# A change to a kernel

A Trainium2 kernel in raw Bass. Each change is traced through the code before it is run; then its result is given, and at the end why.

## The inputs

The reference program's inputs, by name, type and shape:

~~~text
L0_attn_x: float32 [4, 512, 128]
L0_attn_w_qkv: float32 [384, 128]
L0_attn_b_qkv: float32 [384]
L0_attn_w_out: float32 [128, 128]
L0_attn_b_out: float32 [128]
L0_ffn_Wg: float32 [128, 8]
L0_ffn_W1: float32 [8, 128, 256]
L0_ffn_b1: float32 [8, 256]
L0_ffn_W2: float32 [8, 256, 128]
L0_ffn_b2: float32 [8, 128]
L0_c: float32 [4, 128]
L0_wmod: float32 [128, 768]
L1_attn_Wq: float32 [128, 128]
L1_attn_Wk: float32 [128, 128]
L1_attn_Wv: float32 [128, 128]
L1_attn_Wo: float32 [128, 128]
L1_attn_bo: float32 [128]
L1_attn_betas: float32 [1, 4, 1, 1]
L1_attn_mem: float32 [4, 32, 32]
L1_attn_z: float32 [4, 32, 1]
L1_ffn_Wqkv: float32 [6, 128, 3072]
L1_ffn_q_scale: float32 [6, 64]
L1_ffn_k_scale: float32 [6, 64]
L1_ffn_Wo: float32 [6, 1024, 128]
L1_ffn_ln_g: float32 [6, 128]
L1_ffn_ln_b: float32 [6, 128]
L1_ffn_W1: float32 [6, 128, 682]
L1_ffn_b1: float32 [6, 682]
L1_ffn_W2: float32 [6, 341, 128]
L1_ffn_b2: float32 [6, 128]
L1_c: float32 [4, 128]
L1_wmod: float32 [128, 768]
~~~

## The kernel

This version passes the check below. Parts that the changes do not touch are left out, as marked.

~~~python
import math
from contextlib import ExitStack
import numpy as np
import concourse.bass as bass
from concourse import mybir
F32 = mybir.dt.float32
F32R = mybir.dt.float32r
BF16 = mybir.dt.bfloat16
ALU = mybir.AluOpType
ACT = mybir.ActivationFunctionType
AX = mybir.AxisListType
P = 128
# ... lines 13 to 20 left out
DEPTH, HL, DL, WIN = 6, 16, 64, 32
INNER = HL * DL
PAIRS = HL // 2
# ... lines 24 to 27 left out
G = P // GW
# ... lines 29 to 31 left out
def shape_constants():
# ... lines 33 to 39 left out
    i = (p % WIN)[:, None]
    j = np.arange(2 * WIN)[None, :]
    ok = (i <= j) & (j <= i + WIN)
    first = ok & ~((p[:, None] < WIN) & (j < WIN))
    wmask = np.stack([np.where(ok, 0.0, BIG), np.where(first, 0.0, BIG)], 1).astype(f)
    half = np.arange(0, DL, 2, dtype=f)
    inv_freq = f(1.0) / f(10000.0) ** (half / f(DL))
# ... lines 47 to 49 left out
    base = (half + f(0.4 * DL)) / f(1.4 * DL)
    power = (t - S // 2) / f(WIN // 2)
    sc = base[None, :] ** power[:, None]
    sc = np.concatenate([sc, sc], -1)
    sign = np.where(np.arange(DL) < DL // 2, -1.0, 1.0).astype(f)
# ... lines 55 to 57 left out
    rot = rot.reshape(4, T, P, DL).transpose(2, 0, 1, 3).astype(f)
# ... lines 59 to 63 left out
class Chain:
    def __init__(self, eng, sem, base=0):
        self.eng, self.sem, self.base, self.n = eng, sem, base, 0
    def do(self, ins):
        self.mark(ins)
        self.settle()
    def mark(self, ins):
        ins.then_inc(self.sem, 1)
# ... lines 72 to 80 left out
def build(nc, ins, out):
    ctx = ExitStack()
    with ctx:
        def sb(name, shape, dt=F32):
            return ctx.enter_context(nc.sbuf_tensor(name, shape, dt))
        def here():
            return (nc.sbuf_base + 31) // 32 * 32
        def sem(name):
            return ctx.enter_context(nc.semaphore(name))
# ... lines 90 to 94 left out
        wmask = sb("wmask", [P, 2, 2 * WIN])
        rot = sb("rot", [P, 4, T, DL])
# ... lines 97 to 122 left out
        wo = sb("wo", [P, PAIRS, P])
# ... lines 124 to 126 left out
        qks = sb("qks", [P, 2, DEPTH + 1, DL])
        lcol = sb("lcol", [P, DEPTH, 9])
        rtab = sb("rtab", [P, 4, T, DL])
# ... lines 130 to 183 left out
        setup.at = pt_at
# ... lines 185 to 221 left out
        kT = a.take(PAIRS, WIN + S)
        Tm = a.take(HL, 2 * WIN)
        E0 = a.take(HL, 2 * WIN)
# ... lines 225 to 227 left out
        PT = a.take(PAIRS, P)
# ... lines 229 to 231 left out
        V2 = slab[:, 0:G * INNER].rearrange("p (b w f) -> p b w f", b=2, w=G)
        Ex = (E0, slab[:, G * INNER:(G + 1) * INNER].rearrange("p (h k) -> p h k", k=2 * WIN))
# ... lines 234 to 238 left out
        oo = ctx.enter_context(nc.psum_tensor("oo", [P, 2, S], F32))
# ... lines 240 to 242 left out
        AUX = oo[:, 1]
# ... lines 244 to 247 left out
        ld_q, ld_k, ld_v, ld_wo, ld_ff = sem("ld_q"), sem("ld_k"), sem("ld_v"), sem("ld_wo"), sem("ld_ff")
# ... lines 249 to 299 left out
        NORM_AT = {n_: i for i, n_ in enumerate(NORMS)}
        ENTERED = {n_: i for i, n_ in enumerate(n_ for n_ in NORMS if n_[0] != "A")}
        NORM_BANKS = {n_: (sc[:, 1], oo[:, 1]) for n_ in NORMS}
        for b_ in range(B):
            NORM_BANKS["A", b_] = (None, AUX)
            NORM_BANKS["D", b_] = (oo[:, 0], oo[:, 1])
# ... lines 306 to 308 left out
        NORM_BANKS["C", 3] = (oo[:, 0], oo[:, 1])
        LN_COLS = {"A": (CA, SA), "B": (CB, SB), "C": (6 + CA, 6 + SA), "D": (6 + CB, 6 + SB)}
        FFB = (oo, tr, oo)
        WOB = (sc[:, 0], oo[:, 1])
        LD_W = (ld_q, ld_k, ld_v)
        LNB_BANKS = (oo[:, 0], tr[:, 0])
        def wait(eng, s_, v_):
            if v_ > 0:
                eng.wait_ge(s_, v_)
        block = ctx.enter_context(nc.Block())
        N_CONST = []
        NB = DEPTH * B
        NTILE = NB * T
        class Slot:
            def __init__(self, l, b, t):
                self.l, self.b, self.t = l, b, t
                self.n = l * B + b
                self.g = self.n * T + t
                self.later = l > 0
                self.m1 = self.n - 1 if self.n >= 1 else None
                self.m2 = self.n - 2 if self.n >= 2 else None
                self.y0, self.y1 = b * S, (b - 1) % B * S
                self.ahead = None if b == B - 1 and l == DEPTH - 1 else (b + 1) % B * S
        def run_slots(slot):
            for l in range(DEPTH):
                for b in range(B):
                    for t in range(T):
                        slot(Slot(l, b, t))
        TX, TA, TZ, MY, MZ = NTILE - 3, NTILE - 2, NTILE - 1, NB - 2, NB - 1
        LAST_FF = {MY: (pj, tr, pj), MZ: (pj, sc, oo)}
        LAST_DOWN = {MY: tr[:, 0], MZ: tr[:, 1]}
        LAST_TURN = (sc[:, 1], sc[:, 0], tr[:, 0], pj[:, 0])
        @block.sync
        def _(sp):
            def load(dst, src, late=0):
                sp.dma_start(dst, src, allow_slow_non_contiguous=True).then_inc((ld_const, ld_mid, ld_late)[late], 16)
                N_CONST.append(late)
            x_v = ins["L0_attn_x"].rearrange("b (t p) k -> b p t k", p=P)
            def load_x(b):
                sp.dma_start(rows(b), x_v[b]).then_inc(ld_x[b], 16)
            load(ident[:, :], ins["ident"])
            load_x(0)
            for k in range(2):
                load(cT[:, k, :], ins[f"L{k}_c"].rearrange("b k -> k b"))
            for k in range(2):
                load(wmod[:, k, :], ins[f"L{k}_wmod"])
            load(wnat[:, 0:3, :], ins["L0_attn_w_qkv"].rearrange("(a n) k -> n a k", a=3))
            for k, n in enumerate(("L0_attn_w_out", "L1_attn_Wq", "L1_attn_Wk", "L1_attn_Wv", "L1_attn_Wo")):
                load(wnat[:, 3 + k, :], ins[n])
            load(beta[:, 0, :], ins["L1_attn_betas"].rearrange("a h b c -> (a h b c)").partition_broadcast(P))
            sp.wait_ge(zeroed, 1)
            for j in range(2):
                for c in range(3):
                    load(bst[c * GW:(c + 1) * GW, 0, j, :],
                         ins["L0_attn_b_qkv"][j * P:(j + 1) * P].rearrange("(g r) -> r g", g=G), 1)
            load(bv[:, :], ins["L0_attn_b_qkv"][2 * P:3 * P].partition_broadcast(P), 1)
            load(bout[:, 0:1], ins["L0_attn_b_out"].unsqueeze(1), 1)
            load(bout[:, 1:2], ins["L1_attn_bo"].unsqueeze(1), 1)
            load(hm[:, :], ins["hm"], 1)
            load(alibi, ins["alibi"], 1)
            for b in range(1, B):
                load_x(b)
            load(wg[:, :], ins["L0_ffn_Wg"], 2)
            load(mw1, ins["L0_ffn_W1"].rearrange("e k h -> k e h"), 2)
            load(mw2, ins["L0_ffn_W2"].rearrange("e (c k) n -> k e c n", c=2), 2)
            for c in range(2):
                load(mb1[:, :, c], ins["L0_ffn_b1"][:, c * P:(c + 1) * P].rearrange("e k -> k e"), 2)
            load(mb2[:, :], ins["L0_ffn_b2"], 2)
            load(rev[:, :, :], ins["rev"], 2)
            load(causal, ins["causal"], 2)
            sp.wait_ge(zeroed, 3)
            for h in range(H1):
                load(memz[h * D1:(h + 1) * D1, h * D1:(h + 1) * D1], ins["L1_attn_mem"][h], 2)
                load(memz[h * D1:(h + 1) * D1, P + h:P + h + 1], ins["L1_attn_z"][h], 2)
            load(wmask[:, :, :], ins["wmask"], 2)
            load(rot[:, :, :, :], ins["rot"], 2)
            load(qks[:, 0, 0:DEPTH, :], ins["L1_ffn_q_scale"].partition_broadcast(P), 2)
            load(qks[:, 1, 0:DEPTH, :], ins["L1_ffn_k_scale"].partition_broadcast(P), 2)
            for k, n in enumerate(("L1_ffn_ln_g", "L1_ffn_ln_b", "L1_ffn_b2")):
                load(lcol[:, :, k], ins[n].rearrange("l k -> k l"), 2)
            for k, (o, n) in enumerate(CH):
# ... lines 390 to 396 stand in the diff
                             ins["L1_ffn_Wqkv"][l:l + 1, :, k * INNER:(k + 1) * INNER]
# ... lines 398 to 405 stand in the diff
                             ).then_inc(ld_ff, 16)
                for k, (o, n) in enumerate(CH):
                    sp.dma_start(w2[0:n, k, :],
                                 ins["L1_ffn_W2"][l:l + 1, o:o + n, :].rearrange("a k n -> (a k) n")
                                 ).then_inc(ld_ff, 16)
            def windows(g, t):
                sp.wait_ge(v_cp, g * 2 + 2)
                wait(sp, o_mm, g - 1)
                for u in range(2):
                    f = slice(u * S, (u + 1) * S)
                    for w in range(1, G):
                        sp.dma_start(V2[u * DL:(u + 1) * DL, t % 2, w, :],
                                     Vt[(w - 1) * WIN:(w + 1) * WIN, t, f]).then_inc(v2_in[t % 2], 16)
                    sp.dma_start(V2[u * DL + WIN:(u + 1) * DL, t % 2, 0, :], Vt[0:WIN, t, f]
                                 ).then_inc(v2_in[t % 2], 16)
                    if t > 0:
                        sp.dma_start(V2[u * DL:u * DL + WIN, t % 2, 0, :], Vt[P - WIN:P, t - 1, f]
                                     ).then_inc(v2_in[t % 2], 16)
            def slot(s_):
                l, b, t, g = s_.l, s_.b, s_.t, s_.g
                if s_.later and b == 0 and t == 0:
                    qkv_weights(l, 2)
                layer_end = s_.ahead is not None and b == B - 1 and t == T - 1
                if layer_end:
                    qkv_weights(l + 1, 0)
                if g >= 1:
                    windows(g - 1, (t - 1) % T)
                if s_.later and b == 0 and t == 3:
                    wo_weights(l)
                if s_.later and b == 1 and t == 2:
                    ff_weights(l)
                if layer_end:
                    qkv_weights(l + 1, 1)
            def gate_spread(b):
                sp.wait_ge(s_ev, b + 1)
                sp.dma_start(gate_mem[b], sT[0:NE, :]).then_inc(gate_out, 16)
                if b == 0:
                    sp.wait_ge(pv_done, B * H0 // 4)
                if b >= 2:
                    sp.wait_ge(m_sc, (b - 1) * NE)
                sp.wait_ge(gate_out, b * 16 + 16)
                for n in range(TURNED, NE):
                    sp.dma_start(gate_rows[:, b % 2, n - TURNED, :], gate_mem[b, n].partition_broadcast(P)
                                 ).then_inc(gate_in[n], 16)
            for b in range(B):
                gate_spread(b)
            sp.wait_ge(scores, B * H0 * T + 3 * H1 * T)
            for k in range(3):
                sp.dma_start(wqkv[:, k, :], ins["L1_ffn_Wqkv"][0, :, k * INNER:(k + 1) * INNER]
                             ).then_inc(LD_W[k], 16)
            sp.wait_ge(pv_done, B // 2 * 10)
            wo_weights(0)
            ff_weights(0)
            sp.wait_ge(zeroed, 8)
            run_slots(slot)
            windows(TZ, T - 1)
            out_v = out.rearrange("b (t p) k -> b p t k", p=P)
            for b in range(B):
                sp.wait_ge(f_cp, b + 1)
                sp.dma_start(out_v[b], fout[:, b, :].rearrange("p (t k) -> p t k", k=P)).then_inc(st_out, 16)
            sp.wait_ge(st_out, 16 * B)
        n_const, n_mid, n_late = (16 * N_CONST.count(k) for k in range(3))
        def places(k):
            return (H0, H1)[k], k * B * H0, k * B * H0 * T, k * B * H0 // 4
        def made(k, b):
            return (k * B + b) * 2 * G
        @block.tensor
        def _(pe):
            def mm(o, l, r, start=True, stop=True, **k):
                return nc.tensor.matmul(o, l, r, start=start, stop=stop, **k)
            def tp(o, i):
                return nc.tensor.transpose(o, i, ident[0:i.shape[0], 0:i.shape[0]])
            def norm_in(sems, bank, src):
                for t in range(T):
                    last = tp(bank[:, t * P:(t + 1) * P], src[:, t * P:(t + 1) * P])
                last.then_inc(sems[0], 1)
            def norm_back(sems, bank, k):
                pe.wait_ge(sems[3], k + 1)
                for t in range(T):
                    last = tp(bank[:, t * P:(t + 1) * P], xn[:, t, :])
# ... lines 486 to 504 left out
            for k in range(2):
                for j in range(6):
                    last = mm(pj[:, 0, (6 * k + j) * B:(6 * k + j + 1) * B],
# ... lines 508 to 511 left out
            def stack(k, b, i, bank):
                mm(bank, wst[:, k, i % 2, i // 2, :], H(b)).then_inc(st_mm, 1)
            def value_rows(k, b, bank):
                for t in range(T):
                    last = mm(bank[:, t * P:(t + 1) * P], H(b)[:, t * P:(t + 1) * P], wT[:, 4 * k + 2, :])
# ... lines 517 to 525 left out
            def mem_query(b, bank):
                mm(bank, wT[:, 4, :], H(b)).then_inc(qk_mm, 1)
            def memory(b, banks):
                pe.wait_ge(elu_s, b + 1)
                for t in range(T):
                    last = mm(banks[t // 2][:, (t % 2) * (P + H1):(t % 2 + 1) * (P + H1)],
# ... lines 532 to 541 left out
            def out_project(k, b, bank):
                pe.wait_ge(of_ev, k * B + b + 1)
                mm(bank, wT[:, 4 * k + 3, :], OS[b % 2]).then_inc(prj, 1)
            def group_out(k, g):
                gb = places(k)[3]
                pe.wait_ge(o_copied, gb + g + 1)
                for t in range(T):
                    last = tp(oo[:, 0, t * P:(t + 1) * P], OTs[:, t * P:(t + 1) * P])
# ... lines 550 to 560 left out
            def weigh(k, g, i, lo, hi):
                nh = places(k)[0]
                for j in range(lo, hi):
                    for r in range(4):
                        h, q = 4 * g + r, slice(32 * r, 32 * r + 32)
                        last = mm(oo[q, 0, i * P:(i + 1) * P], VH[(h // nh + k) % 2][:, j, h % nh, :],
                                  PTh[:, h % PTR, BLK[i] + j, :], start=(j == 0), stop=(j == i),
                                  skip_group_check=True)
                if j == T - 1:
                    last.then_inc(pv_done, 1)
            def heads(k, h0, h1, each):
                nh, hb, sbs, gb = places(k)
                for h in range(h0, h1 + 2):
# ... lines 574 to 579 left out
                    for i in range(T):
                        if h < h1:
# ... lines 582 to 586 left out
                            mm(SBANK[n % 3][:, 0:(i + 1) * P], q_[:, i * P:(i + 1) * P],
# ... lines 588 to 612 left out
            def first_layer(h):
# ... lines 614 to 616 left out
                if b < B - 1:
# ... lines 618 to 629 left out
                    for f, i in enumerate(FILL.get(r, ())):
# ... lines 631 to 634 left out
                        stack(0, b + 1, i, oo[:, 0] if f else AUX)
                    if r == 12:
                        pe.wait_ge(o_tok, h // 4 - 1)
                        value_rows(0, b + 1, oo[:, 0])
# ... lines 639 to 656 left out
            def logits(b, bank):
                for t in range(T):
                    last = mm(bank[:, t * NE:(t + 1) * NE], H(b)[:, t * P:(t + 1) * P], wg[:, :])
                last.then_inc(lg_mm, 1)
            def up(j):
                b, n = divmod(j, NE)
                for c in range(2):
                    if j >= 1:
                        pe.wait_ge(m_relu, j * 2 - 1 + c)
                    mm(pj[:, c], mw1[:, n, c * P:(c + 1) * P], H(b)).then_inc(m_h, 1)
# ... lines 667 to 676 left out
            def down(j):
                b, n = divmod(j, NE)
                if n == 0:
# ... lines 680 to 684 left out
                    mm(oo[:, 0], mb2[:, :], sT[0:NE, :], stop=False)
                pe.wait_ge(m_sc, j + 1)
                for c in range(2):
                    last = mm(oo[:, 0], mw2[:, n, c, :], hsc[:, j % 2, c, :], start=False,
                              stop=(n == NE - 1 and c == 1))
                last.then_inc(m_y, 1)
            def beside(b, n):
# ... lines 692 to 707 left out
                if b >= 2:
# ... lines 709 to 711 left out
                    if n == 3:
                        memory(b - 2, (sc[:, 1], oo[:, 1]))
# ... lines 714 to 745 left out
            def second_layer():
# ... lines 747 to 769 left out
                out_turn(1, 1, oo[:, 0])
# ... lines 771 to 774 left out
                out_project(1, 1, oo[:, 0])
# ... lines 776 to 784 left out
                    if h == 8:
                        ln_back_("D", 0)
                    if h == 9:
                        pe.wait_ge(x_add, 2 * B + 2)
                        ln_in_("D", 1)
                    if h == 11:
                        pe.wait_ge(y_in, 2)
                        ln_back_("D", 1)
                    if h == 16:
                        pe.wait_ge(y_in, 3)
                        out_turn(1, 2, AUX)
                    if h == 17:
                        out_project(1, 2, AUX)
                heads(1, 8, 16, ending)
                group_out(1, 3)
                for u in range(2):
                    mm(sc[:, u], ident[:, :], YT[:, 0:S])
            def crossing(g, at):
                if (g, at) == (0, 1):
                    out_turn(1, 3, tr[:, 0])
                    pe.wait_ge(x_add, 2 * B + 3)
                    pe.wait_ge(o_tok, B * H0 // 4 + 4)
                    ln_in_("D", 2)
                if (g, at) == (0, 2):
                    out_project(1, 3, tr[:, 1])
                if (g, at) == (1, 1):
                    ln_back_("D", 2)
                    pe.wait_ge(x_add, 2 * B + 4)
                    ln_in_("D", 3)
                if (g, at) == (2, 1):
                    pe.wait_ge(y_in, 4)
                    ln_back_("D", 3)
            normed("A", 0)
            stack_banks(0, 0, 0, 4)
            pe.wait_ge(x_in, 1)
            value_rows(0, 0, sc[:, 0])
            stack_banks(0, 0, 4, 8)
            heads(0, 0, B * H0, into_experts)
            experts()
            second_layer()
            def project(g, t, c):
                if c < 2:
                    wait(pe, v_cp, g * 2 - 1 + c)
                else:
                    pe.wait_ge(rot_ev, g * 4 + c - 1)
                x_, w_ = slice(t * P, (t + 1) * P), slice(c % 2 * S, (c % 2 + 1) * S)
                k = c // 2
                mm(pj[:, c % 2], xs_hi[:, x_], w_hi[k][:, w_], stop=False)
                mm(pj[:, c % 2], xs_hi[:, x_], w_lo[:, k, w_], start=False, stop=False)
                mm(pj[:, c % 2], xs_lo[:, x_], w_hi[k][:, w_], start=False).then_inc(pj_mm, 1)
            def turn(g, t, j):
                pe.wait_ge(qk_rdy, g * 2 + j // 2 + 1)
                for u in range(4):
                    pr = 4 * (j % 2) + u
                    last = tp(tr[:, j % 2, u * P:(u + 1) * P], ra[:, t % 2, j // 2, pr * P:(pr + 1) * P])
                last.then_inc(qk_tr, 1)
            def turn_probs(g, j):
                pe.wait_ge(en_ok, g + 1)
                for u in range(4):
                    pr = 4 * j + u
                    last = tp(tr[:, j, u * P:(u + 1) * P], Ex[g % 2][:, 2 * pr:2 * pr + 2, :])
                last.then_inc(e_tr, 1)
            def window_scores(g, t, i):
                pe.wait_ge(qk_cp, g * 4 + 3 + i)
                if i == 0:
                    pe.wait_ge(masked, g + 1)
                for pr in range(4 * i, 4 * i + 4):
                    for u in range(2):
                        d = slice(u * DL, (u + 1) * DL)
                        for w in range(G):
                            last = mm(sc[w * WIN:(w + 1) * WIN, u, pr * 2 * WIN:(pr + 1) * 2 * WIN],
                                      qT[d, pr, w * WIN:(w + 1) * WIN],
                                      kT[d, pr, t * P + w * WIN:t * P + (w + 2) * WIN],
                                      start=False, stop=True, skip_group_check=True)
                if i == 1:
                    last.then_inc(sc_mm, 1)
            def values(g, i):
                n, t = divmod(g, T)
                if i == 0:
                    pe.wait_ge(pt_cp, g * 2 + 2)
# ... lines 865 to 878 stand in the diff
                o, w = CH[k]
                mm(bank[0:w, 0], w1[:, DI + o:DI + o + w], hB)
                mm(bank[0:w, 1], w1[:, o:o + w], hB).then_inc(w1_mm, 1)
            def slot(s_):
                l, b, t, n, g = s_.l, s_.b, s_.t, s_.n, s_.g
                m1, m2 = s_.m1, s_.m2
                def turn_q():
                    for j in range(2):
                        if g >= 2:
                            pe.wait_ge(qk_cp, (g - 2) * 4 + 3 + j)
                        if t == 1 and m2 is not None and j == 0:
                            pe.wait_ge(lnb_out, m2 + 1)
                        if t == 2 and m2 is not None:
                            pe.wait_ge(ff_ev, m2 * FFC + 2)
                        turn(g - 1, t - 1, j)
                def turn_k():
                    for j in range(2):
                        if g >= 3:
                            pe.wait_ge(pt_cp, (g - 3) * 2 + j + 1)
                        else:
                            pe.wait_ge(qk_cp, (g - 1) * 4 + j + 1)
                        turn(g - 1, t - 1, 2 + j)
                def probs():
                    for j in range(2):
                        pe.wait_ge(qk_cp, (g - 1) * 4 + j + 1)
                        turn_probs(g - 3, j)
                def banks_free():
                    if g == 3:
                        pe.wait_ge(y_in, B + 1)
                    if t == 0 and m2 is not None:
                        pe.wait_ge(lnb_norm, m2 + 1)
                    if t == 1 and m2 is not None:
                        pe.wait_ge(ff_ev, m2 * FFC + 1)
                    if t == 2 and m2 is not None:
                        pe.wait_ge(y_ff, m2 + 2)
                    if t == 3 and m1 is not None:
                        pe.wait_ge(y_att, m1 * 2 + 2)
                def wo_half(m, i):
                    pe.wait_ge(o_cp, (m * T + 2 + 2 * i) * 2)
                    half = slice(i * (S // 2), (i + 1) * (S // 2))
                    for p_ in range(PAIRS):
                        last = mm(WOB[i][:, half], wo[:, p_, :], oT[:, p_, half], start=(p_ == 0),
                                  stop=(p_ == PAIRS - 1))
                    if i == 0:
                        last = mm(sc[:, 0, S // 2:S], w_hi[0][:, 0:P], xs_hi[:, 0:S // 2], start=False,
                                  skip_group_check=True)
                    last.then_inc(wo_mm, 1)
                def ff_down(m):
                    pe.wait_ge(ff_ev, m * FFC + 3)
                    for k, (o, w) in enumerate(CH):
                        last = mm(oo[:, 0], w2[0:w, k, :], fa[0:w, k, :], start=(k == 0), stop=(k == FFC - 1))
                    last.then_inc(w2_mm, 1)
                if b == 0 and t == 0:
                    pe.wait_ge(wl_ok[0], l + 1)
                if t < 2:
                    pe.wait_ge(xs_l, n * 2 + t + 1)
                project(g, t, 0)
                project(g, t, 1)
                if g > 0:
                    crossing(g, 1)
                if t == 1 and m2 is not None:
                    pe.wait_ge(o_cp, (g - 3) * 2)
                    pe.wait_ge(lnb_out, m2 + 1)
                    if b == 2:
                        pe.wait_ge(ld_ff, l * 64 + 64)
                    ff_up(m2, 0, FFB[0])
                if t == 3 and m1 is not None:
                    wo_half(m1, 1)
                if g >= 1:
# ... lines 948 to 954 stand in the diff
                    pe.wait_ge(o_cp, (g - 3) * 2)
                    ff_down(m2)
                if b == 0 and t == 0:
                    pe.wait_ge(wl_ok[1], l + 1)
                project(g, t, 2)
                if g == 0:
                    crossing(g, 1)
                if g >= 3:
                    probs()
                project(g, t, 3)
                crossing(g, 2)
                if g >= 3:
                    banks_free()
                    values(g - 3, 0)
                if g >= 1:
                    turn_k()
                if g >= 3:
                    values(g - 3, 1)
                if t == 0 and m2 is not None:
                    pe.wait_ge(qk_cp, (g - 1) * 4 + 3)
                    norm_back(LNB, LNB_BANKS[1], m2)
                if b == 0 and t == 0:
                    pe.wait_ge(wl_ok[2], l + 1)
                project(g, t, 4)
                if g == 1:
                    pe.wait_ge(zeroed, 10)
                if g >= 1:
                    window_scores(g - 1, (t - 1) % T, 0)
                if t == 1 and m2 is not None:
                    pe.wait_ge(qk_cp, g * 4)
                    ff_up(m2, 1, FFB[1])
                if t == 3 and m1 is not None:
                    pe.wait_ge(xs_f, m1 + 1)
                    pe.wait_ge(o_cp, (g - 2) * 2)
                    norm_in(LNB, LNB_BANKS[0], xsF)
                project(g, t, 5)
                if t == 1 and m2 is not None:
                    pe.wait_ge(o_cp, (g - 2) * 2)
                    pe.wait_ge(ff_ev, m2 * FFC + 1)
                    ff_up(m2, 2, FFB[2])
                if g >= 1:
                    window_scores(g - 1, (t - 1) % T, 1)
            def final(b):
                pe.wait_ge(x_fin, b + 1)
                for t in range(T):
                    last = tp(LAST_TURN[b][:, t * P:(t + 1) * P], fin[:, b, t * P:(t + 1) * P])
                last.then_inc(f_tr, 1)
            def last_out_project(i):
                half = slice(i * (S // 2), (i + 1) * (S // 2))
                for p_ in range(PAIRS):
                    last = mm(WOB[i][:, half], wo[:, p_, :], oT[:, p_, half], start=(p_ == 0),
                              stop=(p_ == PAIRS - 1))
                last.then_inc(wo_mm, 1)
            def last_down(m):
                for k, (o, w) in enumerate(CH):
                    pe.wait_ge(ff_ev, m * FFC + max(k, 1) + 1)
                    last = mm(LAST_DOWN[m], w2[0:w, k, :], fa[0:w, k, :], start=(k == 0), stop=(k == FFC - 1))
                last.then_inc(w2_mm, 1)
            def drain():
                for j in range(2):
                    pe.wait_ge(qk_cp, (TZ - 1) * 4 + 3 + j)
                    turn(TZ, T - 1, j)
                for j in range(2):
                    pe.wait_ge(qk_cp, TZ * 4 + j + 1)
                    turn_probs(TX, j)
                pe.wait_ge(lnb_norm, MY + 1)
                values(TX, 0)
                for j in range(2):
                    pe.wait_ge(pt_cp, TX * 2 + j + 1)
                    turn(TZ, T - 1, 2 + j)
                values(TX, 1)
                pe.wait_ge(qk_cp, TZ * 4 + 3)
                norm_back(LNB, LNB_BANKS[1], MY)
                window_scores(TZ, T - 1, 0)
                window_scores(TZ, T - 1, 1)
                pe.wait_ge(lnb_out, MY + 1)
                for j in range(2):
                    turn_probs(TA, j)
                pe.wait_ge(v_cp, TZ * 2 + 2)
                ff_up(MY, 0, LAST_FF[MY][0])
# ... lines 1035 to 1054 left out
                norm_in(LNB, oo[:, 0], xsF)
# ... lines 1056 to 1066 left out
        def _(ve):
# ... lines 1068 to 1144 left out
            def low(k, b, i, bank):
                g_, j = i // 2, i % 2
                q = slice((j + 1) * GW, (j + 2) * GW)
# ... lines 1148 to 1204 left out
            def group_out(k, g):
# ... lines 1206 to 1208 left out
                s_ = slice(4 * g % (2 * H0), 4 * g % (2 * H0) + 4)
                ve.wait_ge(o_tr, gb + g + 1)
                o = OT(k, b).rearrange("p t (h d) -> p t h d", d=d)[:, :, gl:gl + 4, :]
                i_ = oo[:, 0].rearrange("p (t h d) -> p t h d", t=T, d=PADH)
# ... lines 1213 to 1256 left out
            def first_layer(h):
# ... lines 1258 to 1260 left out
                if b < B - 1:
# ... lines 1262 to 1264 left out
                    for f, i in enumerate(FILL.get(r, ())):
                        low(0, b + 1, i, oo[:, 0] if f else AUX)
                    if r == 12:
                        value_rows(0, b + 1, oo[:, 0])
# ... lines 1269 to 1315 left out
            def add_experts(b):
                ve.wait_ge(m_y, (b + 1) * NE)
                ch.do(v.tensor_scalar(tmp[:, :], oo[:, 0], modT[:, b, GB:GB + 1], None, ALU.mult))
                v.tensor_tensor(X(b), X(b), tmp[:, :], ALU.add).then_inc(x_add, 1)
            def experts():
                for j in range(NE * B):
# ... lines 1322 to 1345 left out
                    if b >= 2:
# ... lines 1347 to 1350 left out
                        if n == 3:
                            memory(b - 2, (sc[:, 1], oo[:, 1]))
# ... lines 1353 to 1369 left out
            def second_layer():
# ... lines 1371 to 1389 left out
                add_out(1, 1, oo[:, 0])
# ... lines 1391 to 1423 left out
            def table_rows(l, dst):
                for k in range(2):
                    qv = qks[:, k, l:l + 1, :]
                    v.tensor_tensor(dst[:, 2 * k], rot[:, 2 * k], qv.broadcast_to([P, T, DL]), ALU.mult)
                    for u in range(2):
                        h_ = slice(u * DL // 2, (u + 1) * DL // 2)
                        o_ = slice((1 - u) * DL // 2, (2 - u) * DL // 2)
                        last = v.tensor_tensor(dst[:, 2 * k + 1, :, h_], rot[:, 2 * k + 1, :, h_],
                                               qks[:, k, l:l + 1, o_].broadcast_to([P, T, DL // 2]),
# ... lines 1433 to 1441 left out
            def rotate(g, t, c):
# ... lines 1443 to 1445 left out
                src = pj[:, c % 2].rearrange("p (h u d) -> p h u d", u=2, d=DL // 2)
                tc_ = rtab[:, 2 * k, t, :].rearrange("p (u d) -> p u d", u=2)
                ts_ = rtab[:, 2 * k + 1, t, :].rearrange("p (u d) -> p u d", u=2)
                wide = [P, PAIRS, 2, DL // 2]
                co = slice(hf * S, (hf + 1) * S)
                v.tensor_tensor(ra[:, t % 2, k, co].rearrange("p (h u d) -> p h u d", u=2, d=DL // 2), src,
                                tc_.unsqueeze(1).broadcast_to(wide), ALU.mult)
                v.tensor_tensor(rb[:, k, co].rearrange("p (h u d) -> p h u d", u=2, d=DL // 2),
                                src[:, :, ::-1, :], ts_.unsqueeze(1).broadcast_to(wide), ALU.mult
                                ).then_inc(rot_ev, 1)
            def lengths(g, c):
                k, hf = c // 2, c % 2
                v.tensor_reduce(ss[:, k, hf * PAIRS:(hf + 1) * PAIRS, 0],
                                sq[:, c % 2].rearrange("p (h d) -> p h d", d=DL), AX.X, ALU.add
# ... lines 1460 to 1464 left out
            def soft1(g):
                ve.wait_ge(sc_mm, g + 1)
                s_v = sc[:, :, :].rearrange("p u (a b) -> p (u a) b", b=2 * WIN)
                v.tensor_reduce(mx, s_v, AX.X, ALU.max).then_inc(mx_ok, 1)
                ve.wait_ge(mx_ok, g + 1)
                v.tensor_tensor(Tm.rearrange("p (a u) b -> p u a b", u=2),
                                sc[:, :, :].rearrange("p u (a b) -> p u a b", b=2 * WIN),
                                mx.rearrange("p (u a) -> p u a", u=2).unsqueeze(3)
                                .broadcast_to([P, 2, PAIRS, 2 * WIN]), ALU.subtract).then_inc(t_sub, 1)
# ... lines 1474 to 1501 left out
            def slot(s_):
# ... lines 1503 to 1523 left out
                if t == 2 and m2 is not None:
                    add_ff(m2, oo[:, 0])
# ... lines 1526 to 1564 left out
            def drain():
# ... lines 1566 to 1579 left out
                ln_stats(LNB, oo[:, 0], MZ, MZ)
                ln_apply(LNB, oo[:, 0], MZ)
# ... lines 1582 to 1591 left out
        def _(ac):
            def act(o, i, f, **k):
                return nc.scalar.activation(o, i, f, **k)
            def log_exp_tables():
                nc.scalar.add_instruction(mybir.InstLoadActFuncSet(
                    name=nc.get_next_instruction_name(), act_func_set_id=LOG_EXP, ins=[], outs=[]))
# ... lines 1598 to 1626 left out
            def group_out(k, g):
# ... lines 1628 to 1631 left out
                act(OTs, oo[:, 0], ACT.Copy).then_inc(o_copied, 1)
# ... lines 1633 to 1658 left out
            def first_layer(h):
# ... lines 1660 to 1662 left out
                if b < B - 1:
                    if r == 2:
                        norm_end("A", b + 1)
                    for f, i in enumerate(FILL.get(r, ())):
                        high(0, b + 1, i, oo[:, 0] if f else AUX)
# ... lines 1668 to 1702 left out
            def second_layer():
# ... lines 1704 to 1713 left out
                out_copy(1, 1, oo[:, 0])
# ... lines 1715 to 1743 left out
            def shifted(dst, y, lo, hi):
                act(dst[0:hp, lo:hi], y[0:hp, lo:hi], ACT.Copy)
                a_ = max(lo, 1)
                return act(dst[hp:P, a_:hi], y[hp:P, a_ - 1:hi - 1], ACT.Copy)
# ... lines 1748 to 1765 left out
            def copy_v(g, t, c):
                ac.wait_ge(pj_mm, g * 6 + c + 5)
                act(Vt[:, t, :].rearrange("p (u a d) -> p a u d", u=2, d=DL)[:, 4 * c:4 * c + 4],
                    pj[:, c].rearrange("p (a u d) -> p a u d", u=2, d=DL), ACT.Copy).then_inc(v_cp, 1)
# ... lines 1770 to 1774 left out
            def take_qk_part(g, t, j):
                ac.wait_ge(qk_tr, g * 4 + j + 1)
                src = tr[:, j % 2].rearrange("p (a b) -> p a b", b=P)
                pr = slice(4 * (j % 2), 4 * (j % 2) + 4)
                dst = qT[:, pr, :] if j < 2 else kT[:, pr, WIN + t * P:WIN + (t + 1) * P]
                act(dst, src, ACT.Copy).then_inc(qk_cp, 1)
            def mask(g, t):
                wait(ac, t_sub, g)
                act(sc[:, :, :].rearrange("p u (a b) -> p (u a) b", b=2 * WIN),
                    wmask[:, 1 if t == 0 else 0, :].unsqueeze(1).broadcast_to([P, HL, 2 * WIN]), ACT.Copy
                    ).then_inc(masked, 1)
            def take_probs(g, j):
# ... lines 1787 to 1789 left out
                act(PT[:, 4 * j:4 * j + 4, :], tr[:, j].rearrange("p (a b) -> p a b", b=P), ACT.Copy
                    ).then_inc(pt_cp, 1)
            def take_out(g, j):
# ... lines 1793 to 1799 left out
                act(oT[:, 4 * j:4 * j + 4, t * P:(t + 1) * P], oo[:, j].rearrange("p (a b) -> p a b", b=P),
# ... lines 1801 to 1915 left out
        def _(gp):
# ... lines 1917 to 1949 left out
            p_.memset(V2, 0.0).then_inc(zeroed, 1)
# ... lines 1951 to 1963 left out
            def scaled(g, t, k):
                gp.wait_ge(sum_ok, g * 2 + k + 1)
                gp.wait_ge(newt, g * 8 + 4 * k + 4)
                r3 = ra[:, t % 2, k, :].rearrange("p (h d) -> p h d", d=DL)
                p_.tensor_tensor(r3, r3, rs[:, k, :].unsqueeze(2).broadcast_to([P, HL, DL]), ALU.mult
                                 ).then_inc(qk_rdy, 1)
            def low_half(k, y, lo, hi):
# ... lines 1971 to 1975 left out
                a_ = max(lo, 1)
                p_.tensor_tensor(xs_lo[hp:P, a_:hi], y[hp:P, a_ - 1:hi - 1], xs_hi[hp:P, a_:hi], ALU.subtract
# ... lines 1978 to 1982 left out
            def normalise(g):
                gp.wait_ge(ri_ok, g + 1)
                e_ = Ex[g % 2]
                p_.tensor_tensor(e_, e_, ri.unsqueeze(2).broadcast_to([P, HL, 2 * WIN]), ALU.mult
# ... lines 1987 to 2013 left out
            p_.memset(kT[:, :, 0:WIN], 0.0).then_inc(zeroed, 1)
# ... lines 2015 to 2019 left out
_INS = ['L0_attn_x', 'L0_attn_w_qkv', 'L0_attn_b_qkv', 'L0_attn_w_out', 'L0_attn_b_out', 'L0_ffn_Wg',
        'L0_ffn_W1', 'L0_ffn_b1', 'L0_ffn_W2', 'L0_ffn_b2', 'L0_c', 'L0_wmod', 'L1_attn_Wq', 'L1_attn_Wk',
        'L1_attn_Wv', 'L1_attn_Wo', 'L1_attn_bo', 'L1_attn_betas', 'L1_attn_mem', 'L1_attn_z',
        'L1_ffn_Wqkv', 'L1_ffn_q_scale', 'L1_ffn_k_scale', 'L1_ffn_Wo', 'L1_ffn_ln_g', 'L1_ffn_ln_b',
# ... lines 2024 to 2037 left out
~~~

## The check

Each version is built for the chip and then run in the instruction-level simulator with its race detector on. The run must end, and the outputs must be finite and agree with the reference within bounds. A version can fail by a data race, a semaphore race, a deadlock, NaN or inf, wrong values, a read of memory that it has not written, or a refusal by the build. The simulator fills memory that was never written with NaN and refuses most reads of bytes that still belong to an earlier tile. The race detector takes semaphore waits and drains, with what follows from them, as order. Queue order serves between TensorE's matmuls and transposes, except in the row-tile case below; on another engine it does not order a compute instruction's write after an earlier compute instruction's read, whatever the distance. It also counts as data races, when nothing orders them, two engines on one PSUM bank and 32-partition quadrant, reads included; two matmuls from different row tiles of one tiling mode into one bank and quadrant; and two Pool instructions in which different Q7 cores both read or both write the same 16 partitions, the cores being counted from each operand's start partition. A wait on an engine's compute instruction covers its earlier compute instructions. Most reads of SBUF or PSUM bytes last written under another tensor's name are refused, padding included.

## Change 1, to the kernel above

~~~diff
--- before.py
+++ after.py
@@ -390,7 +390,7 @@
                 for part_ in range(2):
                     load(lcol[0:n, :, 3 + 3 * part_ + k],
                          ins["L1_ffn_b1"][:, part_ * DI + o:part_ * DI + o + n].rearrange("l k -> k l"), 2)
-            w_v = ins["L1_ffn_Wo"].rearrange("l (p k) n -> l k p n", k=P)
+            w_v = ins["L1_ffn_Wo"].rearrange("l (a o k) n -> l o k a n", o=4, k=DL)
             def qkv_weights(l, k):
                 wait(sp, pj_mm, (l * (T * B) - 1) * 6 + 2 + 2 * k)
                 sp.dma_start(wqkv[:, k, :],
@@ -398,8 +398,8 @@
                              .rearrange("a k n -> (a k) n")).then_inc(LD_W[k], 16)
             def wo_weights(l):
                 wait(sp, wo_mm, l * (2 * B))
-                sp.dma_start(wo[:, :, :], w_v[l:l + 1].rearrange("a k p n -> (a k) p n")
-                             ).then_inc(ld_wo, 16)
+                for o, (u, c) in enumerate(((0, 0), (1, 1), (0, 1), (1, 0))):
+                    sp.dma_start(wo[c * DL:(c + 1) * DL, 4 * u:4 * u + 4, :], w_v[l, o]).then_inc(ld_wo, 16)
             def ff_weights(l):
                 wait(sp, w2_mm, l * B)
                 sp.dma_start(w1[:, :], ins["L1_ffn_W1"][l:l + 1].rearrange("a k n -> (a k) n")
@@ -865,14 +865,15 @@
                     pe.wait_ge(v2_in[t % 2], (n * 20 + 10 * (t // 2) + 10) * 16 if t % 2 else
                                (n * 18 + 10 * (t // 2) + 8) * 16)
                     wait(pe, o_cp, g * 2)
-                for a_ in range(4):
+                for a_ in (2 * i, 2 * i + 1):
                     for w in range(G):
                         q = slice(w * WIN, (w + 1) * WIN)
-                        for u in range(2):
-                            d, k = slice(u * DL, (u + 1) * DL), (u + i) % 2
-                            pr = 4 * k + a_
-                            last = mm(oo[d, k, a_ * P + w * WIN:a_ * P + (w + 1) * WIN],
-                                      V2[d, t % 2, w, pr * DL:(pr + 1) * DL], PT[d, pr, q], skip_group_check=True)
+                        for pr in (2 * a_, 2 * a_ + 1):
+                            for u in range(2):
+                                d, c = slice(u * DL, (u + 1) * DL), (u + pr) % 2
+                                last = mm(oo[c * DL:(c + 1) * DL, u, a_ * P + w * WIN:a_ * P + (w + 1) * WIN],
+                                          V2[d, t % 2, w, pr * DL:(pr + 1) * DL], PT[d, pr, q],
+                                          skip_group_check=True)
                 if i == 1:
                     last.then_inc(o_mm, 1)
             def ff_up(m, k, bank):
@@ -948,7 +949,7 @@
                     turn_q()
                 if t == 1 and m1 is not None:
                     if b == 1:
-                        pe.wait_ge(ld_wo, l * 16 + 16)
+                        pe.wait_ge(ld_wo, l * 64 + 64)
                     pe.wait_ge(t_sub, g - 1)
                     wo_half(m1, 0)
                 if t == 2 and m2 is not None:
~~~

### Trace

1. The diff, hunk by hunk.
 - Hunk 1: the DRAM view `w_v` of `L1_ffn_Wo` becomes "l o k a n" with o=4, k=64.
 - Hunk 2: `wo_weights` goes from one DMA per layer to four, each into `wo[c*DL:(c+1)*DL, 4*u:4*u+4, :]`, each adding 16 to `ld_wo`.
 - Hunk 3: `values` changes which head pairs each call covers, and the bank and partition half of each matmul output in `oo`.
 - Hunk 4: the TensorE wait on `ld_wo` becomes `l * 64 + 64`.

2. The view. `wo` is `[P, PAIRS, P]` = [128, 8, 128], and INNER = 16*64 = 1024. With o=4 and k=64, a = 1024/256 = 4. `w_v[l, o]` has shape [64, 4, 128] and the destination `wo[64 rows, 4 pairs, 128]` has the same shape. Integer indexing of a rearranged view already appears in `x_v[b]`, and double indexing in `gate_mem[b, n]`. The last dim n is contiguous (128 floats, 512 bytes). On the SBUF side dim 0 is the partition and the later dims stay in the row, which is the form the Trainium skill's DMA page asks for.

3. Do the four DMAs cover `wo` once? The (u,c) pairs are (0,0), (1,1), (0,1), (1,0): rows 0-63 with pairs 0-3, rows 64-127 with 4-7, rows 64-127 with 0-3, rows 0-63 with 4-7. These are four disjoint blocks and together the whole tensor, so no part of `wo` remains unwritten and no two DMAs overlap.

4. Semaphore `ld_wo`. Each layer adds 4*16 = 64: 64 after l=0, 128 after l=1, 384 after l=5. TensorE waits for 64, 128, ..., 384 at b == 1, t == 1, before `wo_half(m1, 0)`, where m1 is batch 0 of the same layer and so the first reader of that layer's `wo`. Could a later layer's increments fill the count early? `wo_weights(l)` first waits `wo_mm >= l * (2*B)`. Every `wo_half` increments `wo_mm` once, two per batch, so the layer l-1 matmuls have all finished, and they follow the layer l-1 wait on `ld_wo`. The full total is demanded, as the skill's DMA page requires of a shared completion semaphore: an intermediate value says nothing about which bytes landed, but the full value does. The same line orders the overwrite of `wo` after its old readers. Any other `ld_wo` wait would stand in lines left out.

5. Does the added DMA issue block the sync queue? The four starts have no wait of their own between them; the wait in front is the old one. The last `wo_half` of layer l-1 runs at b=0, t=3 of layer l on TensorE, and the sync queue reaches `wo_weights(l)` after `windows(g-1)` of that same slot, as before. No cycle is added.

6. `values`, trips by hand. Old, i=0: u=0 used bank 0, rows 0-63, pairs 0-3; u=1 used bank 1, rows 64-127, pairs 4-7. i=1 filled the remaining halves.
 New, i=0, a_=0, w=0: pr=0,u=0 gives c=0: bank 0, rows 0-63, columns 0-31. pr=0,u=1 gives c=1: bank 1, rows 64-127. pr=1,u=0 gives c=1: bank 0, rows 64-127. pr=1,u=1 gives c=0: bank 1, rows 0-63.
 Middle, i=1, a_=2, pr=4,5: the same four places at column 256 + 32w. Last, a_=3, w=3, pr=7, u=1: bank 1, rows 0-63, columns 480-511. Each (bank, half, column block) is written once, and 512 fp32 fills a bank without passing its end.

7. Do two row tiles meet in one bank and quadrant? The row tile is fixed by `d`, so u=0 is row tile 0 and u=1 is row tile 64. The output bank index is now `u` itself. Row tile 0 writes only bank 0 and row tile 64 only bank 1, in every trip and across the two calls. Both halves of a bank now come from one row tile, for which queue order serves. The next g keeps the same assignment, and it also waits `o_cp, g*2`. The neighbour in bank 0, `ff_down`, begins at row 0, and `wo_half` contracts over 128 rows. No clash shows.

8. Is the crossed tile legal (rows 0-63 to output rows 64-127)? The skill's TensorE page takes the row position from the SBUF start and the column position from the PSUM start, each at 0/32/64/96. `window_scores` already pairs input row 0 or 64 with outputs at all four quadrants. K=64, M=64, N=32 are unchanged.

9. Flags. Each matmul keeps start=True, which clears written-bits over the bank and its quadrants but no data. Nothing accumulates here, so a later clear cannot spoil a finished block; the skill's PSUM page says that only bits are cleared.

10. Inputs and waits. Call i=0 now needs PT pairs 0-3 and i=1 pairs 4-7; the wait `pt_cp, g*2+2` at i=0 covers both halves of PT. The `v2_in` wait at i=0 asks for the whole window load, unchanged. Both banks were already written in call i=0, so `banks_free()` had to free both before it, and it still precedes the call. Call i=0 now touches rows that were formerly left for i=1. A half-partition reader between could matter, but the `oo` copies printed (`take_out`, `group_out`) take all partitions, and `take_out` needs every bank finished, which only `o_mm` at i == 1 announces. The middle lines of `take_out` are left out.

11. Do head positions agree with the weights? `copy_v` splits natural columns (a u d), so pair pr, part u is head 2*pr + u. PT is turned from `Ex[:, 2*pr:2*pr+2, :]`, giving row half u the same head. With pr = 2*a_ + ((c-u) mod 2), the head is 4*a_ + 2*((c-u) mod 2) + u, so o = 2*((c-u) mod 2) + u. (0,0) gives o=0; (1,1) gives 1; (0,1) gives 2; (1,0) gives 3: exactly the order enumerated.
 `take_out` puts `oo[:, j]` into `oT[:, 4*j:4*j+4]`, so bank u, block a_ lands at pair index 4u + a_, the row `wo[c half, 4u + a_]` holds. The view's `a` is a_, as (a o k) makes a head 4a + o. `wo_half` and `last_out_project` sum over all p_ and all 128 rows, so only the summation order shifts.

12. Drain. `values(TX, 0)` and `values(TX, 1)` stand around `turn`, which writes `tr`; there is no use of `oo` between them. Later drain lines are left out.

13. Weighing. No printed line shows a fault. The riskiest new access is the crossed write to the other half of a bank by the same row tile; it is closed by the bank index `u` in `oo[c * DL:(c + 1) * DL, u, ...]`. Next is the weight permutation, closed by the enumeration in step 11. The version should pass.

Verdict before the run: it passes the check (chance of passing: 92 in 100).

### Result

The version passed the check. It also gave the right result on a Trainium2 chip.

## Why change 1 passed

A near version failed with a data race:

~~~text
PsumBankConflict: PSUM bank conflict (core 0): PE WRITE(oo) and the earlier PE WRITE(oo) both use PSUM bank 7, partitions 0-31, and nothing orders them: the earlier instruction is PE instruction #2776 and engine PE is only synchronized with PE instructions through #2741. PSUM collision: two Tensor Engine matmuls from different row tiles (stationary operands at SBUF partitions 64 and 0, tiling mode 64x64) write the same PSUM bank quadrant (partitions 0-63 and 0-63) without ordering. The PE array runs different row tiles of one tiling mode concurrently; on trn2 this is NRT error 1004 (PSUM_COLLISION) at 4 or more fp32 columns per matmul and silently wrong sums at 1-2 columns.
[cut]
~~~

From that version to this one:

~~~diff
--- before.py
+++ after.py
@@ -391,5 +391,5 @@
                     load(lcol[0:n, :, 3 + 3 * part_ + k],
                          ins["L1_ffn_b1"][:, part_ * DI + o:part_ * DI + o + n].rearrange("l k -> k l"), 2)
-            w_v = ins["L1_ffn_Wo"].rearrange("l (p e u k) n -> l e u k p n", e=2, u=2, k=DL)
+            w_v = ins["L1_ffn_Wo"].rearrange("l (a o k) n -> l o k a n", o=4, k=DL)
             def qkv_weights(l, k):
                 wait(sp, pj_mm, (l * (T * B) - 1) * 6 + 2 + 2 * k)
@@ -399,8 +399,6 @@
             def wo_weights(l):
                 wait(sp, wo_mm, l * (2 * B))
-                for e in range(2):
-                    for u in range(2):
-                        c = (u + e) % 2
-                        sp.dma_start(wo[c * DL:(c + 1) * DL, e::2, :], w_v[l, e, u]).then_inc(ld_wo, 16)
+                for o, (u, c) in enumerate(((0, 0), (1, 1), (0, 1), (1, 0))):
+                    sp.dma_start(wo[c * DL:(c + 1) * DL, 4 * u:4 * u + 4, :], w_v[l, o]).then_inc(ld_wo, 16)
             def ff_weights(l):
                 wait(sp, w2_mm, l * B)
@@ -868,12 +866,11 @@
                                (n * 18 + 10 * (t // 2) + 8) * 16)
                     wait(pe, o_cp, g * 2)
-                for a0 in (0, 2):
+                for a_ in (2 * i, 2 * i + 1):
                     for w in range(G):
                         q = slice(w * WIN, (w + 1) * WIN)
-                        for a_ in (a0, a0 + 1):
+                        for pr in (2 * a_, 2 * a_ + 1):
                             for u in range(2):
-                                d, c, k = slice(u * DL, (u + 1) * DL), (u + a_) % 2, (u + i) % 2
-                                pr = 4 * k + a_
-                                last = mm(oo[c * DL:(c + 1) * DL, k, a_ * P + w * WIN:a_ * P + (w + 1) * WIN],
+                                d, c = slice(u * DL, (u + 1) * DL), (u + pr) % 2
+                                last = mm(oo[c * DL:(c + 1) * DL, u, a_ * P + w * WIN:a_ * P + (w + 1) * WIN],
                                           V2[d, t % 2, w, pr * DL:(pr + 1) * DL], PT[d, pr, q],
                                           skip_group_check=True)
~~~

The place most easily broken is the half-crossing in `values`: a pair's output can now land in the other 64 rows of a bank. The row tile is set by `d`, hence by `u`. The index `u` in `oo[c * DL:(c + 1) * DL, u, ...` keeps row tile 0 in the first bank and row tile 64 in the second, for both calls, every `pr` and every g.

The near version took the bank from `k = (u + i) % 2` and the half from `c = (u + a_) % 2`. With i=0, a_=0, u=0, row tile 0 writes the first bank, rows 0-63. With i=1, a_=1, u=1, row tile 64 writes the same bank and rows. The other bank meets both tiles likewise. That matches the message (stationary partitions 64 and 0, both on 0-63); it names bank 7 but not which of `oo`'s two banks that is, nor the loop trips.

The deciding rule stands in the message and in the Trainium skill's PSUM page: different row tiles of one tiling mode must not write one bank and quadrant unordered. The kernel before the change wrote `oo[d, k, ...`, so each row tile kept to its own rows and the swap of banks did no harm.

The weights agree: `enumerate(((0, 0), (1, 1), (0, 1), (1, 0)))` is the head order the crossing produces.

The trace in hindsight. The forecast was right. Step 7 decided it: "Row tile 0 writes only bank 0 and row tile 64 only bank 1", across both calls. Step 11 closed the value risk, with o = 2*((c-u) mod 2) + u giving 0, 1, 2, 3. Steps 10 and 12 leaned on left-out lines: the middle of `take_out`, any half-partition reader of `oo`, and the rest of the drain. The pass settles these for the simulator's run, and the chip result was right too. Any further `ld_wo` wait, left open in step 4, caused no failure.

To carry over. When matmuls on half of the rows are remapped to other PSUM halves or banks, list for each bank and quadrant which stationary start partitions write it over all calls, since queue order does not separate different row tiles of one tiling mode.
